# A change to a kernel

A Trainium2 kernel in raw Bass. Each change is traced through the code before it is run; then its result is given, and at the end why.

## The inputs

From the reference program:

~~~python
kernel_name = 'mk_conv_attn_hybrid_d2_conv_nhwc512_r4_5d5030'
~~~

The reference program's inputs, by name, type and shape:

~~~text
x: float32 [4, 16, 16, 128]
L0_conv_ln_g: float32 [128]
L0_conv_ln_b: float32 [128]
L0_conv_wq: float32 [128, 128]
L0_conv_bq: float32 [128]
L0_conv_wv: float32 [128, 128]
L0_conv_bv: float32 [128]
L0_conv_dw_w: float32 [128, 1, 7, 7]
L0_conv_dw_b: float32 [128]
L0_conv_pw_w: float32 [2, 128, 1, 1]
L0_conv_mq_w: float32 [128, 128]
L0_conv_mq_b: float32 [128]
L0_conv_mk_w: float32 [128, 128]
L0_conv_mk_b: float32 [128]
L0_conv_mv_w: float32 [128, 128]
L0_conv_mv_b: float32 [128]
L0_conv_mo_w: float32 [128, 128]
L0_conv_mo_b: float32 [128]
L0_conv_mlp_w: float32 [128, 128]
L0_conv_mlp_b: float32 [128]
L1_attn_w_qkv: float32 [384, 128]
L1_attn_w_proj: float32 [128, 128]
L1_attn_b_proj: float32 [128]
L1_ffn_Wq: float32 [512, 128]
L1_ffn_bq: float32 [512]
L1_ffn_ln_g: float32 [64]
L1_ffn_ln_b: float32 [64]
L1_ffn_keys0: float32 [64, 32]
L1_ffn_keys1: float32 [64, 32]
L1_ffn_expert_down: float32 [4096, 128]
L1_ffn_expert_up: float32 [4096, 128]
~~~

## The kernel

This version passes the check below. Parts that the changes do not touch are left out, as marked.

~~~python
from contextlib import ExitStack
import concourse.bass as bass
from concourse import mybir
ALU = mybir.AluOpType
ACT = mybir.ActivationFunctionType
X = mybir.AxisListType.X
F32 = mybir.dt.float32
F16 = mybir.dt.float16
BF16 = mybir.dt.bfloat16
U16 = mybir.dt.uint16
P = 128
B = 4
SIDE = 16
C = 128
NT = 2
N = NT * P
H = 8
DH = C // H
# ... lines 19 to 23 left out
TOP = 16
NK = 64
QD = 64
E = 128
# ... lines 28 to 31 left out
LO = 4
HI = E // LO
CONV_DVE = 4
FOLDED = 4
FILL = 2
# ... lines 37 to 53 stand in the diff
FRONT_JOBS = {
    "A1a": ["qimg", "qT"], "A1b": ["qhT"],
    "A2d": ["offs"],
    "A3a": ["WT"], "A3b": ["interp"], "A3c": ["vT"],
    "A4": ["kh", "vh"],
    "F5a": ["S0_0", "S0_1"], "F5c": ["P0_0", "P0_1"],
    "F6a": ["O0"], "F6b": ["aT"], "F6c": ["msa"],
    "F7a": ["zT"], "F7b": ["mlp"],
    "F8a": ["tT"], "F8b": ["k1", "q1"], "F8c": ["v1"],
# ... lines 63 to 65 left out
    "F10a": ["P1_0", "P1_1", "P1_2", "P1_3"], "F10b": ["P1_4", "P1_5", "P1_6", "P1_7"],
    "F11a": ["O1"], "F11t": ["OT"], "F11b": ["a1T"], "F11c": ["proj"],
    "F12": ["fT"],
}
EXPERT_JOBS = {
    "NS": ["keys"],
    "N0a": ["Q0"], "N0h": ["Q1"],
    "N0b": ["qsT0"], "N0c": ["S2_00", "S2_01"], "N0d": ["qsT1"], "N0e": ["S2_10", "S2_11"], "N0f": ["norm0"], "N0g": ["norm1"],
    "N3a": ["wT", "eT"], "N3h": ["wT1", "eT1"],
    "N4": ["I"],
    "N5a": ["G0"], "N5b": ["G1"],
    "N6a": ["Y"], "N6b": ["YT"],
}
ORDERS = {
    "tensor": """A1a.0 A1b.0 A2d.0 A3a.0 A3b.0 A3c.0 A4.0 F5a.0 A1a.1 A1b.1 F5c.0 F6a.0 W.0 NS.0 F6b.0 F6c.0 F7a.0 F7b.0
        F8a.0 W.1 W.2 F8b.0 F9b.0 F9a.0 A2d.1 F9c.0 A3a.1 A3b.1 A3c.1 A4.1 W.3 W.4 F9d.0 F8c.0 F10a.0 F10b.0
        F11a.0 W.5 F11t.0 F5a.1 F11b.0 F11c.0 A1a.2 F5c.1 F12.0 N0a.0 F6a.1 N0h.0 F6b.1 N0b.0 F6c.1 N0c.0 N0f.0
        N0d.0 F7a.1 F7b.1 N0e.0 F8a.1 F8b.1 N0g.0 F9b.1 F9a.1 A1b.2 F9c.1 A2d.2 F8c.1 A3a.2 F9d.1 A3b.2 A3c.2
        F10a.1 F10b.1 F11a.1 A4.2 W.6 W.7 F11t.1 F5a.2 F11b.1 F11c.1 N3a.0 N4.0 F5c.2 F12.1 N0a.1 N0h.1 W.8
        F6a.2 A1a.3 W.9 F6b.2 N0b.1 F6c.2 N0c.1 N0d.1 N0f.1 N5a.0 F7a.2 N0e.1 F7b.2 N5b.0 F8a.2 F8b.2 A2d.3
        F9b.2 F9a.2 F9c.2 N0g.1 F8c.2 N6a.0 A1b.3 F9d.2 A3a.3 F10a.2 A3b.3 F10b.2 A3c.3 F11a.2 N4.1 A4.3 F11t.2
        F5a.3 F11b.2 N6b.0 F11c.2 N3a.1 F5c.3 F12.2 N0a.2 N0h.2 F6a.3 F6b.3 N0b.2 F6c.3 N0c.2 N0f.2 N5a.1 N5b.1
        F7a.3 N0d.2 F7b.3 N0e.2 N0g.2 F8a.3 F8b.3 F9b.3 F9a.3 F9c.3 N6a.1 F9d.3 N4.2 F10a.3 F10b.3 F8c.3 F11a.3
        F11t.3 W.10 W.11 N6b.1 F11b.3 F11c.3 W.12 N3a.2 W.13 W.14 W.15 W.16 F12.3 N0a.3 N0h.3 N0b.3 N0c.3 N0f.3
        N0d.3 N0g.3 N0e.3 N5a.2 W.17 N5b.2 W.18 N4.3 N6a.2 N6b.2 N3a.3 N3h.3 N5a.3 N5b.3 N6a.3 N6b.3""".split(),
# ... lines 91 to 101 stand in the diff
        N2a.0 N0g.0 F8b.1 F9b.1 F9a.1 F9c.1 N2b.0 F9d.1 N2d.0 N2c.0 N2e.0 N2f.0 F11a.1 F5a.2 A0a.3 F11c.1 N3a.0
        N3b.0 N0a.1 F6a.2 N0h.1 N0b.1 N0d.1 F6c.2 N1_0.1 N1_1.1 N0f.1 N1_2.1 F7b.2 N2a.1 A2c.3 N5a.0 N2b.1 N5b.0
        F8b.2 F9b.2 F9a.2 F9c.2 N2c.1 N0g.1 F9d.2 N1_3.1 N2d.1 N2e.1 F11a.2 N2f.1 F5a.3 N6b.0 F11c.2 N3a.1 N0a.2
        N0h.2 A3a.1 F6a.3 N0b.2 N3b.1 A3a.2 N1_0.2 N0d.2 F6c.3 N0f.2 A3a.3 N1_1.2 N5a.1 N2a.2 N5b.1 F7b.3 N1_2.2
        F8b.3 N2b.2 N0g.2 F9b.3 F9a.3 F9c.3 N2c.2 F9d.3 N1_3.2 N2d.2 N2e.2 N2f.2 F11a.3 N6b.1 F11c.3 N3a.2 N0a.3
        N0h.3 N0b.3 N3b.2 N0d.3 N1_0.3 N1_1.3 N0f.3 N1_2.3 N1_3.3 N0g.3 N5a.2 N5b.2 N2a.3 N2d.3 N2b.3 N2c.3
        N6b.2 N2e.3 N2f.3 N3a.3 N3b.3 N3h.3 N3i.3 N5a.3 N5b.3 N6b.3""".split(),
    "gpsimd": """A2b.0 F8b.0 F8b.1 A3a.0 A0a.0 A0b.0 A2a.0 A4.0 A0a.1 A2b2.0 A2a2.0 A0b.1 NS.0 A2a.1 F8b.2 A2a2.1 F6c.0
        A2b.1 F8b.3 F7b.0 A2b2.1 A3a.1 A4.1 A0a.2 A0b.2 F11c.0 N0a.0 N0h.0 A2a.2 F6c.1 A2a2.2 A2b.2 A2b2.2 N0f.0
        F7b.1 N2a.0 N0g.0 A3a.2 N2d.0 N2c.0 A4.2 N2f.0 F11c.1 A0a.3 A0b.3 N0a.1 N0h.1 A2a.3 F6c.2 A2a2.3 A2b.3
        N0f.1 A2b2.3 F7b.2 N2a.1 A3a.3 N0g.1 N2d.1 A4.3 N2c.1 N2f.1 F11c.2 N0a.2 N0h.2 F6c.3 N0f.2 F7b.3 N2a.2
        N2c.2 N0g.2 N2d.2 N2f.2 F11c.3 N0a.3 N0h.3 N0f.3 N0g.3 N2a.3 N2d.3 N2c.3 N2f.3""".split(),
# ... lines 114 to 138 left out
VEC = {n: i for i, n in enumerate(["lng", "lnb", "bq", "bv", "dwb", "mqb", "mkb"])}
def offsets(parts):
    out, at = {}, 0
# ... lines 142 to 145 left out
def build(nc, x_in, wa_in, wb_in, ws_in, rows_in, out):
# ... lines 147 to 152 left out
    with ctx:
        def sb(name, shape, dt=F32):
            return ctx.enter_context(nc.sbuf_tensor(name, [P] + list(shape), dt))
        def sem(name):
            return ctx.enter_context(nc.semaphore(name))
# ... lines 158 to 164 left out
        def A(n):
            at, k = offA[n]
            return wa[:, at:at + k]
        def Bw(n):
            at, k = offB[n]
            return wb[:, at:at + k]
        def Sw(n):
            at, k = offS[n]
            return ws[:, at:at + k]
        def vec(n):
            at = offA["vecs"][0] + VEC[n]
# ... lines 176 to 226 left out
        selM = sb("selM", [NT * H])
        bias = sb("bias", [NT * H, 2, SEG])
        PT1 = sb("PT1", [H, 2, N])
        PT0 = sb("PT0", [4, N])
# ... lines 231 to 237 stand in the diff
        queries = sb("queries", [NT, H * QD])
        sq = qn = queries
        sqT = queries[:, :, :].rearrange("p t (c n) -> p t c n", c=4)
        qsT = sb("qsT", [NT, 4, P])
        ssq = sb("ssq", [NT, 2, H])
        qrstd = sb("qrstd", [NT, H])
        nrm = sb("nrm", [NT * 2 * H])
        inv = sb("inv", [NT * 2 * H])
        vraw = sb("vraw", [NT * H, 2, TOP])
        v16 = sb("v16", [NT * H, 2, TOP])
# ... lines 248 to 259 stand in the diff
        we = weights[:, 0:2 * NT * H * CELLS].rearrange("p (a g c) -> p a g c", a=2, g=NT * H)
        R = weights[:, :].bitcast(F16).rearrange("p (s l n) -> p s l n", s=2, l=LO)
        masked = sb("masked", [2 * NT * H * CELLS])
# ... lines 263 to 269 stand in the diff
        YTs = W2[:, :, :].rearrange("p s n -> p (s n)")[:, 0:2 * N].bitcast(F32)
        outs = eT[:, 0, :].bitcast(F32).rearrange("p (t c) -> p t c", t=NT)
        kss = sb("kss", [3, 4])
        wmean = sb("wmean", [2, H])
        WqC = Bw("Wq")
        rpart = onehot[:, 0:NR].bitcast(BF16)
# ... lines 276 to 283 left out
        def row3(n):
            at, k = offR[n]
            return rows3[0:3, at:at + k]
# ... lines 287 to 316 left out
        qvar_ready = sem("qvar_ready")
        qrstd_ready = sem("qrstd_ready")
        sqT_ready = sem("sqT_ready")
        inv_ready = sem("inv_ready")
# ... lines 321 to 332 stand in the diff
        out_stored = sem("out_stored")
        dve_chain = sem("dve_chain")
        act_chain = sem("act_chain")
        pool_chain = sem("pool_chain")
        def full(eng, job, b):
            k, n = jobs[job, b]
            eng.wait_ge(bank_full[k], n)
            return psum[k]
        def freed(ins, job, b):
            ins.then_inc(bank_free[jobs[job, b][0]], 1)
        def read_out(eng, job, b):
            k, n = jobs[job, b]
            eng.wait_ge(bank_free[k], n)
        def chained(eng, semaphore):
            count = [0]
            def link(ins):
                count[0] += 1
                ins.then_inc(semaphore, 1)
                eng.wait_ge(semaphore, count[0])
# ... lines 352 to 361 left out
        def conv_rows(eng, first, last):
            dw = A("dw").rearrange("p (a b) -> p a b", a=KS)
            tv = taps[:, :, :].rearrange("p (a b) (y x) -> p y x a b", a=KS, y=G8)
            for ky in range(first, last):
                for kx in range(0, KS, 2):
                    n = min(2, KS - kx)
                    q = qpad[:, ky:ky + 15:2, kx:kx + 16].rearrange("p y (x r) -> p y x r", r=2)[:, :, :, 0:n]
                    ins = eng.tensor_tensor(tv[:, :, :, ky, kx:kx + n], q,
                                            dw[:, ky, kx:kx + n].unsqueeze(1).unsqueeze(1).broadcast_to(
                                                [P, G8, G8, n]), ALU.mult)
            return ins
        def sampling_weights(eng, unit, link, b):
            n = slice(0, NP_)
            read_out(eng, "offs", b)
            link(unit.tensor_tensor(crd[n, 0, :], tanh_[n, :], A("refs")[n, :], ALU.add))
            link(unit.tensor_scalar(crd[n, 1, :], crd[n, 0, :], 1.0, 4.0, ALU.add, ALU.mult))
            link(unit.tensor_scalar(crd[n, 2, :], crd[n, 1, :], 1.0, 0.5 * (SIDE - 1), ALU.add, ALU.mult))
            link(unit.tensor_tensor(hatw[n, 0, :, :], A("iota")[n, :].unsqueeze(1).broadcast_to([NP_, 2, SIDE]),
                                 crd[n, 2, :].unsqueeze(2).broadcast_to([NP_, 2, SIDE]), ALU.subtract))
            link(unit.tensor_scalar(hatw[n, 1, :, :], hatw[n, 0, :, :], 0.0, None, ALU.max))
            link(unit.tensor_scalar(hatw[n, 2, :, :], hatw[n, 0, :, :], 0.0, None, ALU.min))
            link(unit.tensor_tensor(hatw[n, 1, :, :], hatw[n, 2, :, :], hatw[n, 1, :, :], ALU.subtract))
            link(unit.tensor_scalar(hatw[n, 2, :, :], hatw[n, 1, :, :], 1.0, 0.0, ALU.add, ALU.max))
            unit.tensor_tensor(Wp[n, :, :], hatw[n, 2, 1, :].unsqueeze(2).broadcast_to([NP_, SIDE, SIDE]),
                            hatw[n, 2, 0, :].unsqueeze(1).broadcast_to([NP_, SIDE, SIDE]),
                            ALU.mult).then_inc(hatw_ready, 1)
        def first_halves(b):
            return list(range(NT)) if b < B - 1 else [0]
        def part(ap, halves):
            return ap if len(halves) == NT else ap.rearrange("p (c t n) -> p c t n", c=NCH, t=NT)[:, :, halves[0], :]
# ... lines 392 to 402 stand in the diff
        def _(sp):
            sp.dma_start(x_sb[:, 0, :, :], x_in[0]).then_inc(x_loaded[0], 16)
            sp.dma_start(wa[:, :], wa_in).then_inc(wa_loaded, 16)
            sp.dma_start(bq_row[0:1, :], rows_in[0:1, 0:C]).then_inc(bq_loaded, 16)
# ... lines 407 to 416 left out
        def _(pe):
# ... lines 418 to 424 left out
            def bias_rows(o, n):
                mm(o[:, 0:N], ones3[0:3, :], row3(n).unsqueeze(1).broadcast_to([3, NT, C]), start=True, stop=False)
            def transposes(job, b, pairs):
                o = take(job, b)
                for at, src in pairs:
                    k, m = src.shape
                    last = nc.tensor.transpose(o[0:m, at:at + k], src, ident[0:k, 0:k])
                done(last, job, b)
            mm = nc.tensor.matmul
            def W(k):
                if k == 0:
                    pe.wait_ge(preset, 1)
                for _ in range(FILL):
                    mm(psum[7][:, :], ones3[:, :], ones3[:, :].unsqueeze(1).broadcast_to([P, 4, P]), start=True, stop=True)
# ... lines 439 to 453 left out
            def A1b(b):
# ... lines 455 to 461 left out
            def A3a(b):
# ... lines 463 to 465 left out
            def A3b(b):
# ... lines 467 to 471 left out
            def A3c(b):
# ... lines 473 to 478 left out
            def A4(b):
# ... lines 480 to 495 left out
            def F5c(b):
                banks = [take(f"P0_{j}", b) for j in range(2)]
                for t in range(NT):
                    read_out(pe, f"S0_{t}", b)
                    for hp in range(4):
                        at = (hp % 2) * N + t * P
# ... lines 502 to 504 left out
            def F6a(b):
# ... lines 506 to 509 left out
                for t in range(NT):
                    for hp in range(4):
                        at = (t * H + 2 * hp) * (DH + 1)
# ... lines 513 to 553 left out
            def F8c(b):
# ... lines 555 to 588 left out
            def F10a(b):
                read_out(pe, "bT", b)
                weights_of(b, 0)
            def F10b(b):
# ... lines 593 to 613 left out
            def F11t(b):
                read_out(pe, "O1", b)
                transposes("OT", b, [(t * N + j * P, OT[:, j, t * P:t * P + P]) for t in range(NT) for j in range(2)])
            def F11b(b):
# ... lines 618 to 627 left out
            def F12(b):
# ... lines 629 to 633 left out
            def query(b, t):
                o = take(f"Q{t}", b)
                mm(o[:, :], ones3[0:3, :], row3("fbq"), start=True, stop=False)
                if t == 0:
                    read_out(pe, "fT", b)
                done(mm(o[:, :], fT[:, b % 2, t * P:t * P + P], WqC[:, :], start=False, stop=True), f"Q{t}", b)
            def N0a(b):
# ... lines 641 to 644 left out
            def N0h(b):
# ... lines 646 to 649 left out
            def key_scores(b, t):
                read_out(pe, f"qsT{t}", b)
                for j in range(2):
                    o = take(f"S2_{t}{j}", b)
                    for i in range(2):
                        last = mm(o[:, i * 256:i * 256 + 256], qsT[:, t, 2 * j + i, :], KB[:, :],
                                  start=True, stop=True)
                    done(last, f"S2_{t}{j}", b)
            def N0b(b):
                query_transposes(b, 0)
            def N0c(b):
# ... lines 661 to 663 left out
            def N0d(b):
                query_transposes(b, 1)
            def N0e(b):
                key_scores(b, 1)
            def norms(b, t):
                pe.wait_ge(sqT_ready, NT * b + t + 1)
                o = take(f"norm{t}", b)
                for c in range(4):
                    last = mm(o[:, 4 * c:4 * c + 4], sqT[:, t, c, :], Bw("hm32"), start=True, stop=True)
                done(last, f"norm{t}", b)
            def N0f(b):
                norms(b, 0)
            def N0g(b):
# ... lines 677 to 683 stand in the diff
            def N3a(b):
                slot_transposes(b, first_halves(b), "T")
            def N3h(b):
                slot_transposes(b, [1], "T1")
# ... lines 688 to 694 stand in the diff
                        last = mm(o[HI * q:HI * q + HI, lo * 64:lo * 64 + 64], down[:, lo, :], fq[:, q],
                                  start=True, stop=True)
                done(last, "I", b)
            def N5a(b):
                pe.wait_ge(onehot_dve_ready, b + 1)
                scatter(b, 0)
            def N5b(b):
                if b == B - 1:
# ... lines 703 to 715 stand in the diff
                if b == 0:
                    pe.wait_ge(up_ready, 1)
# ... lines 718 to 724 stand in the diff
            def N6b(b):
                read_out(pe, "Y", b)
                transposes("YT", b, [(t * P, YTs[:, t * P:t * P + P]) for t in range(NT)])
            do = {"W": W, "A1a": A1a, "A1b": A1b, "A2d": A2d, "A3a": A3a, "A3b": A3b, "A3c": A3c, "A4": A4, "F5a": F5a,
                  "F5c": F5c, "F6a": F6a, "F6b": F6b, "F6c": F6c, "F7a": F7a, "F7b": F7b, "F8a":
                  F8a, "F8b": F8b, "F8c": F8c, "F9a": F9a, "F9b": F9b, "F9c": F9c, "F9d": F9d, "F10a": F10a,
                  "F10b": F10b, "F11a": F11a, "F11t": F11t, "F11b": F11b, "F11c": F11c, "F12": F12, "NS": NS,
                  "N0a": N0a, "N0h": N0h, "N0b": N0b, "N0c": N0c, "N0d": N0d, "N0e": N0e, "N0f": N0f, "N0g": N0g, "N3a": N3a, "N3h": N3h, "N4": N4, "N5a": N5a, "N5b": N5b, "N6a": N6a, "N6b": N6b}
# ... lines 733 to 736 left out
        def _(ac):
            fn = nc.scalar.activation
            link = chained(ac, act_chain)
            def normalized(k, src, b):
                ac.wait_ge(rstd_ready[k], b + 1)
                for t in range(NT):
                    last = fn(hat[:, k, t, :], src[:, t, :], ACT.Identity, scale=rstd[:, k, t:t + 1],
# ... lines 744 to 748 left out
            def A1a(b):
# ... lines 750 to 755 left out
                freed(fn(inner, o[:, 0:N].rearrange("p (a b) -> p a b", b=SIDE), ACT.Identity), "qimg", b)
                o = full(ac, "qT", b)
                freed(fn(qT[:, :].rearrange("p (c s) -> p s c", s=2),
                         o[:, 0:N].rearrange("p (s c) -> p s c", s=2), ACT.Identity, bias=vec("bq")), "qT", b)
            def A1b(b):
                o = full(ac, "qhT", b)
                freed(fn(qhT[:, b % 2, :], o[:, 0:N], ACT.Identity, bias=vec("mqb")), "qhT", b)
            def A2c(b):
                ac.wait_ge(conv_ready, b + 1)
                fn(osb[:, :], conv[:, :], ACT.Gelu, bias=vec("dwb")).then_inc(osb_ready, 1)
# ... lines 766 to 768 left out
            def A3a(b):
                o = full(ac, "WT", b)
                freed(fn(WTs[:, :, :], o[:, 0:NT * NP_].rearrange("p (s n) -> p s n", s=NT), ACT.Identity), "WT", b)
            def A3b(b):
                o = full(ac, "interp", b)
                freed(fn(ips[0:NP_, :], o[0:NP_, 0:C], ACT.Identity), "interp", b)
            def A3c(b):
# ... lines 776 to 778 left out
            def A4(b):
# ... lines 780 to 787 left out
            def F5b(b):
# ... lines 789 to 798 left out
            def F5c(b):
# ... lines 800 to 828 left out
            def F8c(b):
# ... lines 830 to 838 left out
            def F10a(b):
                weights_of(b, range(0, H // 2))
            def F10b(b):
# ... lines 842 to 847 left out
            def F11t(b):
                o = full(ac, "O1", b)
                freed(fn(OT[:, :, :], o[:, :].rearrange("p (j n) -> p j n", j=2), ACT.Identity), "O1", b)
            def F11b(b):
                o = full(ac, "a1T", b)
                freed(fn(attT[:, 1, :], o[:, 0:N], ACT.Identity), "a1T", b)
            def F12(b):
                normalized(3, t1[:, b % 2, :, :], b)
                stored(ac, b, 2)
                o = full(ac, "fT", b)
                freed(fn(fT[:, b % 2, :], o[:, 0:N], ACT.Identity), "fT", b)
            def squares(b, t):
# ... lines 860 to 862 left out
                fn(sq[:, t, :], o[:, :], ACT.Square).then_inc(sq_ready, 1)
            def N0a(b):
                squares(b, 0)
            def N0h(b):
                squares(b, 1)
            def gain_and_bias(b, t):
                o = full(ac, f"qsT{t}", b)
                freed(fn(qsT[:, t, :, :], o[:, :].rearrange("p (c n) -> p c n", c=4), ACT.Identity,
                         scale=Bw("fln")[:, 0:1], bias=Bw("fln")[:, 1:2]), f"qsT{t}", b)
                read_out(ac, f"qsT{t}", b)
                fn(sqT[:, t, :, :], qsT[:, t, :, :], ACT.Square).then_inc(sqT_ready, 1)
            def key_scores(b, t):
                if b >= 1:
                    ac.wait_ge(i16_ready, NT * (b - 1) + t + 1)
                for j in range(2):
                    o = full(ac, f"S2_{t}{j}", b)
                    freed(fn(S[:, t, 8 * j:8 * j + 8, :], o[:, :].rearrange("p (l e) -> p l e", e=NK),
                             ACT.Identity), f"S2_{t}{j}", b)
            def N0b(b):
                gain_and_bias(b, 0)
            def N0c(b):
                key_scores(b, 0)
            def N0d(b):
                gain_and_bias(b, 1)
            def N0e(b):
                key_scores(b, 1)
            def experts_and_exponentials(b, t):
# ... lines 890 to 903 stand in the diff
                o = full(ac, "e" + job, b)
                freed(fn(part(eT[0:KC, 0, :], halves), part(o[0:KC, :], halves), ACT.Copy), "e" + job, b)
            def N3a(b):
                if b >= 1:
# ... lines 908 to 911 left out
            def N3h(b):
                slot_copies(b, [1], "T1")
            def N4(b):
                if b >= 1:
                    read_out(ac, "G1", b - 1)
                o = full(ac, "I", b)
                for q in range(4):
                    r = slice(HI * q, HI * q + HI)
                    last = fn(act[r, :, :, q, :].rearrange("p t g l -> p (t g) l"),
                              o[r, 0:4 * 64].rearrange("p (l n) -> p n l", l=LO), ACT.Gelu)
                freed(last, "I", b)
            def N6a(b):
                o = full(ac, "Y", b)
                freed(fn(YTs[:, :], o[:, 0:N], ACT.Identity), "Y", b)
# ... lines 926 to 932 stand in the diff
                    do[s](b)
        @block.vector
        def _(dve):
            v = nc.vector
            link = chained(dve, dve_chain)
            def statistics(k, src):
                for t in range(NT):
                    last = v.bn_stats(stats[:, k, t, :], src[:, t, :])
# ... lines 941 to 944 left out
                v.tensor_scalar(negmean[:, k, :], mv[:, k, :, 0], -1.0, None, ALU.mult)
                v.tensor_scalar(veps[:, k, :], mv[:, k, :, 1], LN_EPS, None, ALU.add).then_inc(var_ready[k], 1)
# ... lines 947 to 950 left out
            def A2c(b):
# ... lines 952 to 957 left out
                v.tensor_reduce(conv[:, :], taps[:, 0:n, :].rearrange("p k n -> p n k"), X,
                                ALU.add).then_inc(conv_ready, 1)
            def A3a(b):
# ... lines 961 to 969 left out
            def normalize(job, k, b, step):
# ... lines 971 to 983 left out
            def F7b(b):
                read_out(dve, "mlp", b)
                v.tensor_tensor(t0[:, b % 2, :, :], gl[:, :, :], z[:, :, :], ALU.add).then_inc(t0_ready, 1)
                dve.wait_ge(t0_ready, b + 1)
                statistics(2, t0[:, b % 2, :, :])
            def F8b(b):
                read_out(dve, "k1", b)
                link(v.tensor_reduce(cent[:, :, :], kE[:, :, :].rearrange("p j (s n) -> p j s n", n=SEG), X, ALU.add))
                v.tensor_tensor(centBD[:, :, :].rearrange("p (j h) s -> p j h s", j=2),
                                cent[:, :, :].unsqueeze(2).broadcast_to([P, 2, 4, SEG]),
                                Bw("hm32").unsqueeze(1).unsqueeze(3).broadcast_to([P, 2, 4, SEG]),
                                ALU.mult).then_inc(centbd_ready, 1)
# ... lines 996 to 1012 left out
            def F9c(b):
# ... lines 1014 to 1018 left out
                v.tensor_tensor(bias[:, :, 1, :], pen[:, :, :],
                                selM[:, :].unsqueeze(2).broadcast_to([P, NT * H, SEG]),
                                ALU.subtract).then_inc(bias_ready, 1)
# ... lines 1022 to 1046 left out
            def NS(b):
# ... lines 1048 to 1055 left out
                v.tensor_tensor(kn[k, :].rearrange("p (a d) -> p a d", a=4),
                                keys[k, :].rearrange("p (a d) -> p a d", a=4),
                                kss[k, 2, :].unsqueeze(2).broadcast_to([NK, 4, 32]), ALU.mult).then_inc(kn_ready, 1)
# ... lines 1059 to 1076 left out
            def variances(b, t):
                dve.wait_ge(sq_ready, NT * b + t + 1)
                link(v.tensor_reduce(ssq[:, t, 0, :], sq[:, t, :].rearrange("p (h q) -> p h q", h=H), X, ALU.add))
                v.tensor_scalar(ssq[:, t, 1, :], ssq[:, t, 0, :], 1.0 / QD, LN_EPS, ALU.mult,
                                ALU.add).then_inc(qvar_ready, 1)
# ... lines 1082 to 1088 left out
            def N0a(b):
                variances(b, 0)
            def N0h(b):
                variances(b, 1)
            def N0b(b):
                normalized_queries(b, 0)
            def N0d(b):
# ... lines 1096 to 1116 left out
            def norms(b, t):
                n = slice(t * 2 * H, t * 2 * H + 2 * H)
# ... lines 1119 to 1132 left out
            def sums(b, t):
                n, h = slice(t * 2 * H, t * 2 * H + 2 * H), slice(t * H, t * H + H)
                dve.wait_ge(inv_ready, NT * b + t + 1)
                dve.wait_ge(i16_ready, NT * b + t + 1)
                v.tensor_tensor(v16[:, h, :, :].rearrange("p g a k -> p (g a) k"),
                                vraw[:, h, :, :].rearrange("p g a k -> p (g a) k"),
                                inv[:, n].unsqueeze(2).broadcast_to([P, 2 * H, TOP]),
                                ALU.mult).then_inc(v16_ready, 1)
                dve.wait_ge(v16_ready, NT * b + t + 1)
                for i0, r, c, at in CELL_BLOCKS:
# ... lines 1143 to 1149 stand in the diff
                link(last)
                for g in range(t * H, t * H + H):
                    last = v.match_replace(dst[:, g, :], c8[:, g, i, :], src[:, g, :], MARK)
# ... lines 1153 to 1158 stand in the diff
                    candm[:, h, :].rearrange("p g c -> p (g c)").unsqueeze(1).broadcast_to([P, 2, H * CELLS]), MARK,
                    we[:, :, h, :].rearrange("p a g c -> p a (g c)"), ALU.is_equal, ALU.mult))
                link(v.tensor_reduce(zs[:, 0, h], wem[:, 0, h, :], X, ALU.add))
                v.reciprocal(zs[:, 1, h], zs[:, 0, h]).then_inc(wem_ready, 1)
            def N2a(b):
                sums(b, 0)
                mark(b, 0, 0, cand, candx)
            def N2b(b):
                mark(b, 0, 1, candx, candm)
# ... lines 1168 to 1173 stand in the diff
                sums(b, 1)
                mark(b, 1, 0, cand, candx)
            def N2e(b):
                mark(b, 1, 1, candx, candm)
            def N2f(b):
                chosen(b, 1)
            def slot_rows(b, halves, job):
                n = b + halves[-1] if b == B - 1 else b
                read_out(dve, "e" + job, b)
                v.tensor_scalar(part(eT[0:KC, 1, :], halves), part(eT[0:KC, 0, :], halves), LO - 1, None, ALU.bitwise_and)
                v.tensor_scalar(part(eT[0:KC, 2, :], halves), part(eT[0:KC, 0, :], halves), E - LO, None,
# ... lines 1185 to 1187 left out
                freed(v.scalar_tensor_tensor(part(W2[0:KC, 1, :], halves), part(o[0:KC, :], halves), W_SCALE,
                                             part(W2[0:KC, 0, :], halves), ALU.mult, ALU.subtract), "w" + job, b)
                dve.wait_ge(eT_ready, n + 1)
                for lo in range(LO):
                    last = v.tensor_scalar(part(lom[0:KC, lo, :], halves), part(eT[0:KC, 1, :], halves), float(lo), None,
                                           ALU.is_equal)
                link(last)
                read_out(dve, "w" + job, b)
                for lo in range(LO):
                    if len(halves) == NT:
                        v.tensor_tensor(R[0:KC, :, lo, :], W2[0:KC, :, :],
                                        lom[0:KC, lo, :].unsqueeze(1).broadcast_to([KC, 2, NCH * N]), ALU.mult)
                    else:
                        for s in range(2):
                            v.tensor_tensor(part(R[0:KC, s, lo, :], halves), part(W2[0:KC, s, :], halves),
                                            part(lom[0:KC, lo, :], halves), ALU.mult)
            def N3a(b):
                if b >= 1:
                    full(dve, "G1", b - 1)
                slot_rows(b, first_halves(b), "T")
            def N3h(b):
                slot_rows(b, [1], "T1")
            def N3b(b):
                for hi in range(HI):
# ... lines 1212 to 1247 left out
        def _(pool):
            g_ = nc.gpsimd
# ... lines 1250 to 1261 left out
            g_.memset(vA[:, :, :, DH:DH + 1], 1.0).then_inc(preset, 1)
            pool.wait_ge(preset, 1)
            def inverse_root(k, b):
                pool.wait_ge(var_ready[k], b + 1)
                link(g_.tensor_tensor(rstd[:, k, :], veps[:, k, :], mhalf[:, 0:NT], ALU.pow))
                g_.tensor_tensor(shift[:, k, :], negmean[:, k, :], rstd[:, k, :], ALU.mult).then_inc(rstd_ready[k], 1)
# ... lines 1268 to 1270 left out
            def A0b(b):
# ... lines 1272 to 1276 left out
                g_.tensor_tensor(xln[:, :, :], xln[:, :, :],
                                 A("lnb").unsqueeze(1).broadcast_to([P, NT, C]), ALU.add).then_inc(xln_ready, 1)
            def A2a(b):
# ... lines 1280 to 1282 left out
                if b == 0:
                    conv_rows(g_, CONV_DVE, KS).then_inc(taps_pool_ready, 1)
# ... lines 1285 to 1302 left out
            def A3a(b):
                if b >= 1:
                    sampling_weights(pool, g_, link, b)
            def A4(b):
                read_out(pool, "kh", b)
                g_.tensor_tensor(kBD0[:, b % 2, :, :], khT[:, :].unsqueeze(1).broadcast_to([P, H, NP_]),
                                hm.unsqueeze(2).broadcast_to([P, H, NP_]), ALU.mult).then_inc(kbd0_ready, 1)
# ... lines 1310 to 1315 left out
            def NS(b):
                k = slice(0, NK)
                pool.wait_ge(kss_ready, 1)
                g_.tensor_tensor(kss[k, 2, :], kss[k, 1, :], mhalf[k, 0:4], ALU.pow).then_inc(kinv_ready, 1)
                pool.wait_ge(ws_loaded, 16)
                g_.tensor_copy(ident16[:, :], ident)
                g_.tensor_copy(Epat16[:, :], Sw("Epat"))
                g_.tensor_scalar(up[:, :, :].rearrange("p l c -> p (l c)"), Sw("upR"), 1.0 / W_SCALE, None,
                                 ALU.mult).then_inc(up_ready, 1)
            def query_roots(b, t):
                pool.wait_ge(qvar_ready, NT * b + t + 1)
                g_.tensor_tensor(qrstd[:, t, :], ssq[:, t, 1, :], mhalf[:, 0:H], ALU.pow).then_inc(qrstd_ready, 1)
            def N0a(b):
                query_roots(b, 0)
            def N0h(b):
                query_roots(b, 1)
            def inverse_norms(b, t):
                n = slice(t * 2 * H, t * 2 * H + 2 * H)
                read_out(pool, f"norm{t}", b)
                g_.tensor_tensor(inv[:, n], nrm[:, n], mhalf[:, 0:2 * H], ALU.pow).then_inc(inv_ready, 1)
            def N0f(b):
                inverse_norms(b, 0)
            def N0g(b):
# ... lines 1339 to 1368 stand in the diff
                if b >= 1:
                    full(pool, "G1", b - 1)
                    read_out(pool, "G1", b - 1)
                cells(b, 0)
            def N2c(b):
                if b >= 1:
                    read_out(pool, "eT", b - 1)
# ... lines 1376 to 1381 left out
            do = {"A0a": A0a, "A0b": A0b, "A2a": A2a, "A2a2": A2a2, "A2b": A2b, "A2b2": A2b2, "A3a": A3a, "A4": A4, "F6c": F6c, "F7b": F7b,
                  "F11c": F11c, "NS": NS, "N0a": N0a, "N0h": N0h, "N0f": N0f, "N0g": N0g, "N2a":
# ... lines 1384 to 1387 left out
def kernel(**inputs):
# ... lines 1389 to 1393 left out
    def bc(v, n=P):
        return np.broadcast_to(v.reshape(1, -1), (n, v.size))
# ... lines 1396 to 1443 left out
~~~

## The check

Each version is built for the chip and then run in the instruction-level simulator with its race detector on. The run must end, and the outputs must be finite and agree with the reference within bounds. A version can fail by a data race, a semaphore race, a deadlock, NaN or inf, wrong values, a read of memory that it has not written, or a refusal by the build. The simulator fills memory that was never written with NaN and refuses most reads of bytes that still belong to an earlier tile.

## Change 1, to the kernel above

~~~diff
--- before.py
+++ after.py
@@ -37,17 +37,8 @@
 W_SCALE = 2.0 ** 15
 CELL_BLOCKS = [(0, 1, 16, 0), (1, 1, 8, 16), (2, 2, 5, 24), (4, 4, 3, 34), (8, 8, 1, 46)]
 CELLS = 54
-SLOT_SUMS = [
-    (1, 1, 1, 53, -1, 8),
-    (9, 9, 1, 43, -3, 4),
-    (13, 13, 1, 29, -5, 2),
-    (15, 15, 1, 16, -5, 1),
-    (16, 18, 1, 44, -3, 4),
-    (20, 22, 1, 30, -5, 2),
-    (22, 27, 1, 36, -5, 2),
-]
-SLOT_COPIES = [(0, 0, 1, 1), (24, 17, 9, 2), (26, 32, 1, 1)]
-SLOTS = 27
+SLOT_SUMS = [(1, 8, 53, -1), (9, 4, 43, -3), (18, 4, 44, -3), (13, 2, 32, 4)]
+SLOTS = 32
 HC = 4
 KC = HC * SLOTS
 NCH = H // HC
@@ -91,11 +82,11 @@
     "scalar": """A0b.0 A1a.0 A2c.0 A2d.0 A1b.0 A3a.0 A3b.0 A3c.0 A4.0 A0b.1 F5b.0 A1a.1 A1b.1 F5c.0 F6b.0 F7a.0 F7b.0
         F8a.0 A2c.1 F8b.0 A2d.1 F9a.0 A3a.1 A3b.1 A3c.1 F8c.0 A4.1 F10a.0 F10b.0 A0b.2 F11t.0 F11b.0 F5b.1 F12.0
         F5c.1 N0a.0 N0h.0 F6b.1 N0b.0 N0c.0 A1a.2 F7a.1 N0d.0 F7b.1 N0e.0 F8a.1 F8b.1 N2p.0 A2c.2 F9a.1 A2d.2
-        A3a.2 F8c.1 A3b.2 A1b.2 N2q.0 A3c.2 F10a.1 F10b.1 F11t.1 A4.2 F11b.1 N3a.0 F5b.2 F12.1 F5c.2 N0a.1 N4.0
+        A3a.2 F8c.1 A3b.2 A1b.2 N2q.0 A3c.2 F10a.1 F10b.1 F11t.1 A4.2 F11b.1 N2r.0 N2s.0 N3a.0 F5b.2 F12.1 F5c.2 N0a.1 N4.0
         A0b.3 N0h.1 F6b.2 N0b.1 A1a.3 N0c.1 N0d.1 F7a.2 N0e.1 F7b.2 F8a.2 A2c.3 F8b.2 A2d.3 N2p.1 F9a.2 F8c.2
-        A3a.3 N6a.0 F10a.2 A3b.3 F10b.2 A1b.3 N2q.1 A3c.3 F11t.2 A4.3 F11b.2 F5b.3 N3a.1 F12.2 F5c.3 N0a.2 N0h.2
+        A3a.3 N6a.0 F10a.2 A3b.3 F10b.2 A1b.3 N2q.1 A3c.3 F11t.2 A4.3 F11b.2 F5b.3 N2r.1 N2s.1 N3a.1 F12.2 F5c.3 N0a.2 N0h.2
         F6b.3 N0b.2 N0c.2 N4.1 F7a.3 N0d.2 F7b.3 N0e.2 F8a.3 F8b.3 N2p.2 F9a.3 F10a.3 F10b.3 N6a.1 F8c.3 N2q.2
-        F11t.3 F11b.3 N3a.2 F12.3 N0a.3 N0h.3 N0b.3 N0c.3 N4.2 N0d.3 N0e.3 N6a.2 N2p.3 N2q.3 N3a.3 N3h.3 N4.3
+        F11t.3 F11b.3 N2r.2 N2s.2 N3a.2 F12.3 N0a.3 N0h.3 N0b.3 N0c.3 N4.2 N0d.3 N0e.3 N6a.2 N2p.3 N2q.3 N2r.3 N3a.3 N2s.3 N3h.3 N4.3
         N6a.3""".split(),
     "vector": """A0a.0 A2c.0 A3a.0 NB.0 A0a.1 F5a.0 NS.0 F6a.0 F6c.0 F7b.0 A2c.1 F8b.0 F9b.0 F9a.0 F9c.0 F9d.0 A0a.2
         F11a.0 F5a.1 F11c.0 N0a.0 F6a.1 N0b.0 N0h.0 F6c.1 N0d.0 N1_0.0 N1_1.0 N1_2.0 N0f.0 F7b.1 N1_3.0 A2c.2
@@ -231,7 +222,7 @@
         t1 = sb("t1", [2, NT, C])
         fT = sb("fT", [2, N])
         onehot = sb("onehot", [HI * NCH * N], F16)
-        OH = onehot[:, :].rearrange("p (n q v g) -> p n q v g", n=NCH * NT, q=4, v=HI)
+        OH = onehot[:, :].rearrange("p (n a q v i) -> p n a q v i", n=NCH * NT, a=8, q=4, v=HI)
         early = onehot[:, :].bitcast(F32)
         S = sb("S", [NT, 2 * H, NK])
         Sx = sb("Sx", [H, NK])
@@ -248,12 +239,10 @@
         i16 = sb("i16", [NT * H, 2, TOP], U16)
         act = sb("act", [NT, 32, 4, LO])
         if_ = sb("if", [NT * H, 2, TOP])
-        ab = sb("ab", [NT * H, 2, TOP])
-        dv = ab
         cands = sb("cands", [2 * NT * H * CELLS])
         cand, candx = (cands[:, i * NT * H * CELLS:(i + 1) * NT * H * CELLS].rearrange(
             "p (g c) -> p g c", g=NT * H) for i in range(2))
-        candm = cand
+        candm = sb("candm", [NT * H, CELLS])
         lom = cands[:, 0:LO * NCH * N // 2].bitcast(F16).rearrange("p (l n) -> p l n", l=LO)
         c8 = sb("c8", [NT * H, 2, 8])
         weights = sb("weights", [LO * NCH * N])
@@ -263,7 +252,7 @@
         prod = masked[:, 0:NT * 32 * 4 * LO].rearrange("p (t g e) -> p t g e", t=NT, g=32)
         wem = masked[:, 0:2 * NT * H * CELLS].rearrange("p (a g c) -> p a g c", a=2, g=NT * H)
         zs = sb("zs", [2, NT * H])
-        slots = sb("slots", [2, NT * H, SLOTS])
+        es = sb("es", [NT * H, SLOTS])
         wn = sb("wn", [NT * H, SLOTS])
         W2 = sb("W2", [2, NCH * N], F16)
         eT = sb("eT", [3, NCH * N], U16)
@@ -321,12 +310,14 @@
         rows3_ready = sem("rows3_ready")
         v16_ready = sem("v16_ready")
         i16_ready = sem("i16_ready")
-        dv_ready = sem("dv_ready")
-        ab_ready = sem("ab_ready")
+        cand_ready = sem("cand_ready")
+        exp_ready = sem("exp_ready")
         if_ready = sem("if_ready")
         we_ready = sem("we_ready")
         wem_ready = sem("wem_ready")
+        merged_ready = sem("merged_ready")
         slots_ready = sem("slots_ready")
+        es_ready = sem("es_ready")
         eT_ready = sem("eT_ready")
         onehot_dve_ready = sem("onehot_dve_ready")
         out_ready = sem("out_ready")
@@ -392,11 +383,11 @@
         def masks(unit, hi, halves):
             e = eT[0:KC, 2, :]
             if len(halves) == NT:
-                return unit.tensor_scalar(OH[0:KC, :, :, hi, :], e.rearrange("p (n q g) -> p n q g", n=NCH * NT, q=4),
-                                          float(LO * hi), None, ALU.is_equal)
+                return unit.tensor_scalar(OH[0:KC, :, :, :, hi, :].rearrange("p n a q i -> p (n a q) i"),
+                                          e.rearrange("p (m i) -> p m i", i=4), float(LO * hi), None, ALU.is_equal)
             t = halves[0]
-            return unit.tensor_scalar(OH[0:KC, t:NCH * NT:NT, :, hi, :],
-                                      e.rearrange("p (n q g) -> p n q g", n=NCH * NT, q=4)[:, t:NCH * NT:NT],
+            return unit.tensor_scalar(OH[0:KC, t:NCH * NT:NT, :, :, hi, :].rearrange("p n a q i -> p n (a q) i"),
+                                      e.rearrange("p (n m i) -> p n m i", n=NCH * NT, i=4)[:, t:NCH * NT:NT],
                                       float(LO * hi), None, ALU.is_equal)
         block = ctx.enter_context(nc.Block())
         @block.sync
@@ -677,7 +668,8 @@
                 norms(b, 1)
             def slot_transposes(b, halves, job):
                 pe.wait_ge(slots_ready, NT * b + halves[-1] + 1)
-                for kind, src in (("w", wn[:, :, :]), ("e", slots[:, 1, :, :])):
+                pe.wait_ge(es_ready, NT * b + halves[-1] + 1)
+                for kind, src in (("w", wn[:, :, :]), ("e", es[:, :, :])):
                     transposes(kind + job, b, [
                         ((c * NT + t) * P, src[:, t * H + c * HC:t * H + (c + 1) * HC, :].rearrange("p h s -> p (h s)"))
                         for c in range(NCH) for t in halves])
@@ -688,7 +680,7 @@
             def N4(b):
                 p = b % 2
                 down = Bw("down").rearrange("p (l m) -> p l m", l=LO)
-                fq = fT[:, p, :].rearrange("p (t q g) -> p q t g", t=NT, q=4)
+                fq = fT[:, p, :].rearrange("p (m q i) -> p q m i", q=4, i=4)
                 o = take("I", b)
                 for q in range(4):
                     for lo in range(LO):
@@ -703,13 +695,14 @@
                     pe.wait_ge(onehot_dve_ready, b + 2)
                 scatter(b, 1)
             def scatter(b, t):
-                OHv = OH[0:KC, :, :, :, :].rearrange("p n q v g -> p n g (q v)")
-                Rv = R[0:KC, :, :, :].rearrange("p s l (c t q g) -> p c t g s q l", c=NCH, t=NT, g=32)
+                OHv = OH[0:KC, :, :, :, :, :].rearrange("p n a q v i -> p n a i (q v)")
+                Rv = R[0:KC, :, :, :].rearrange("p s l (c t a q i) -> p c t a i s q l", c=NCH, t=NT, a=8, q=4)
                 o = take(f"G{t}", b)
                 for g in range(32):
                     for c in range(NCH):
                         for s in range(2):
-                            last = mm(o[:, g * 16:g * 16 + 16], OHv[:, c * NT + t, g], Rv[:, c, t, g, s],
+                            last = mm(o[:, g * 16:g * 16 + 16], OHv[:, c * NT + t, g // 4, g % 4],
+                                      Rv[:, c, t, g // 4, g % 4, s],
                                       start=(c == 0 and s == 0), stop=(c == NCH - 1 and s == 1))
                 done(last, f"G{t}", b)
             def N6a(b):
@@ -718,7 +711,7 @@
                 for t in range(NT):
                     read_out(pe, f"G{t}", b)
                 o = take("Y", b)
-                pv = prod[:, :, :, :].rearrange("p t g (q l) -> p l t q g", q=4)
+                pv = prod[:, :, :, :].rearrange("p t (a i) (q l) -> p l (t a) q i", i=4, q=4)
                 for lo in range(LO):
                     last = mm(o[:, 0:N], up[:, lo, :], pv[:, lo], start=(lo == 0), stop=(lo == LO - 1))
                 done(last, "Y", b)
@@ -890,14 +883,24 @@
                 h = slice(t * H, t * H + H)
                 ac.wait_ge(i16_ready, NT * b + t + 1)
                 fn(if_[:, h, :, :], i16[:, h, :, :], ACT.Copy).then_inc(if_ready, 1)
-                ac.wait_ge(dv_ready, NT * b + t + 1)
-                fn(ab[:, h, :, :], dv[:, h, :, :], ACT.Exp).then_inc(ab_ready, 1)
+                ac.wait_ge(cand_ready, NT * b + t + 1)
+                fn(we[:, 0, h, :], cand[:, h, :], ACT.Exp).then_inc(exp_ready, 1)
             def N2p(b):
                 if b >= 1:
-                    read_out(ac, "G1", b - 1)
+                    full(ac, "G1", b - 1)
                 experts_and_exponentials(b, 0)
             def N2q(b):
                 experts_and_exponentials(b, 1)
+            def expert_slots(b, t):
+                h = slice(t * H, t * H + H)
+                if b >= 1:
+                    full(ac, "eT", b - 1)
+                ac.wait_ge(merged_ready, NT * b + t + 1)
+                fn(es[:, h, :], wem[:, 1, h, 0:SLOTS], ACT.Copy).then_inc(es_ready, 1)
+            def N2r(b):
+                expert_slots(b, 0)
+            def N2s(b):
+                expert_slots(b, 1)
             def slot_copies(b, halves, job):
                 o = full(ac, "w" + job, b)
                 link(fn(part(W2[0:KC, 0, :], halves), part(o[0:KC, :], halves), ACT.Identity, scale=W_SCALE))
@@ -926,7 +929,7 @@
             do = {"A0b": A0b, "A1a": A1a, "A1b": A1b, "A2c": A2c, "A2d": A2d, "A3a": A3a, "A3b": A3b, "A3c":
                   A3c, "A4": A4, "F5b": F5b, "F5c": F5c, "F6b": F6b, "F7a": F7a, "F7b": F7b, "F8a": F8a, "F8b":
                   F8b, "F8c": F8c, "F9a": F9a, "F10a": F10a, "F10b": F10b, "F11t": F11t, "F11b": F11b, "F12": F12, "N0a": N0a,
-                  "N0h": N0h, "N0b": N0b, "N0c": N0c, "N0d": N0d, "N0e": N0e, "N2p": N2p, "N2q": N2q, "N3a":
+                  "N0h": N0h, "N0b": N0b, "N0c": N0c, "N0d": N0d, "N0e": N0e, "N2p": N2p, "N2q": N2q, "N2r": N2r, "N2s": N2s, "N3a":
                   N3a, "N3h": N3h, "N4": N4, "N6a": N6a}
             for s, b in schedule("scalar"):
                 if s in do:
@@ -1143,7 +1146,8 @@
                     last = v.tensor_tensor(cand[:, h, at:at + r * c].rearrange("p g (r c) -> p g r c", r=r),
                                            v16[:, h, 0, i0:i0 + r].unsqueeze(3).broadcast_to([P, H, r, c]),
                                            v16[:, h, 1, 0:c].unsqueeze(2).broadcast_to([P, H, r, c]), ALU.add)
-                link(last)
+                last.then_inc(cand_ready, 1)
+                dve.wait_ge(cand_ready, NT * b + t + 1)
             def mark(b, t, i, src, dst):
                 for g in range(t * H, t * H + H):
                     last = v.max(c8[:, g, i, :], src[:, g, :])
@@ -1153,6 +1157,7 @@
                 link(last)
             def chosen(b, t):
                 h = slice(t * H, t * H + H)
+                dve.wait_ge(exp_ready, NT * b + t + 1)
                 dve.wait_ge(we_ready, NT * b + t + 1)
                 link(v.scalar_tensor_tensor(
                     wem[:, :, h, :].rearrange("p a g c -> p a (g c)"),
@@ -1168,6 +1173,7 @@
             def N2c(b):
                 if b >= 1:
                     dve.wait_ge(slots_ready, NT * b)
+                    dve.wait_ge(es_ready, NT * b)
                     full(dve, "Y", b - 1)
                 chosen(b, 0)
             def N2d(b):
@@ -1339,30 +1345,23 @@
                 inverse_norms(b, 1)
             def cells(b, t):
                 h = slice(t * H, t * H + H)
-                pool.wait_ge(v16_ready, NT * b + t + 1)
-                vv = v16[:, h, :, :].rearrange("p g a k -> p (g a) k")
-                g_.tensor_tensor(dv[:, h, :, :].rearrange("p g a k -> p (g a) k"), vv,
-                                 vv[:, :, 0:1].broadcast_to([P, 2 * H, TOP]), ALU.subtract).then_inc(dv_ready, 1)
-                for s, (src, ready, op) in enumerate(((ab, ab_ready, ALU.mult), (if_, if_ready, ALU.add))):
-                    pool.wait_ge(ready, NT * b + t + 1)
-                    for i0, r, c, at in CELL_BLOCKS:
-                        last = g_.tensor_tensor(
-                            we[:, s, h, at:at + r * c].rearrange("p g (r c) -> p g r c", r=r),
-                            src[:, h, 0, i0:i0 + r].unsqueeze(3).broadcast_to([P, H, r, c]),
-                            src[:, h, 1, 0:c].unsqueeze(2).broadcast_to([P, H, r, c]), op)
+                pool.wait_ge(if_ready, NT * b + t + 1)
+                for i0, r, c, at in CELL_BLOCKS:
+                    last = g_.tensor_tensor(
+                        we[:, 1, h, at:at + r * c].rearrange("p g (r c) -> p g r c", r=r),
+                        if_[:, h, 0, i0:i0 + r].unsqueeze(3).broadcast_to([P, H, r, c]),
+                        if_[:, h, 1, 0:c].unsqueeze(2).broadcast_to([P, H, r, c]), ALU.add)
                 last.then_inc(we_ready, 1)
             def merge(b, t):
                 h = slice(t * H, t * H + H)
                 pool.wait_ge(wem_ready, NT * b + t + 1)
-                src, dst = wem[:, :, h, :], slots[:, :, h, :]
-                for at, c, step, n in SLOT_COPIES:
-                    g_.tensor_copy(dst[:, :, :, at:at + n], src[:, :, :, c:c + step * (n - 1) + 1:step])
-                for at, c, step, c2, step2, n in SLOT_SUMS:
-                    end = c2 + step2 * (n - 1) - 1
-                    last = g_.tensor_tensor(dst[:, :, :, at:at + n], src[:, :, :, c:c + n],
-                                            src[:, :, :, c2:end:step2], ALU.add)
-                link(last)
-                g_.tensor_tensor(wn[:, h, :], slots[:, 0, h, :],
+                for at, n, c, step in SLOT_SUMS:
+                    end = c + step * (n - 1) + (1 if step > 0 else -1)
+                    last = g_.tensor_tensor(wem[:, :, h, at:at + n], wem[:, :, h, at:at + n],
+                                            wem[:, :, h, c:end:step], ALU.add)
+                last.then_inc(merged_ready, 1)
+                pool.wait_ge(merged_ready, NT * b + t + 1)
+                g_.tensor_tensor(wn[:, h, :], wem[:, 0, h, 0:SLOTS],
                                  zs[:, 1, h].unsqueeze(2).broadcast_to([P, H, SLOTS]), ALU.mult)\
                     .then_inc(slots_ready, 1)
             def N2a(b):
~~~

### Trace

1. The hunks, in order.
   - `SLOT_SUMS` gets four in-place entries, `SLOT_COPIES` goes, and `SLOTS` becomes 32, so `KC` = 128.
   - The scalar schedule gains N2r and N2s.
   - `OH` has a new axis order (n a q v i).
   - `ab`/`dv` and `slots` go; `candm` and `es` become own tensors; `wn` grows.
   - Semaphores: `dv_ready` and `ab_ready` out; `cand_ready`, `exp_ready`, `merged_ready`, `es_ready` in.
   - `masks`, N4's `fq`, `scatter` and N6a's `pv` are reindexed. `slot_transposes` reads `es` and waits `es_ready`.
   - Scalar: Exp from `cand` into `we[:, 0]`; N2p waits `full` G1; `expert_slots` is new.
   - Vector: `sums` signals `cand_ready`; `chosen` waits `exp_ready`; N2c waits `es_ready`.
   - Pool: `cells` keeps only the index half, and `merge` is in place.

2. Do the slots still hold every selectable cell? Cells are (row, col): 0..15 row 0, 16..23 row 1, 24..33 rows 2 and 3 by 5, 34..45 rows 4 to 7 by 3, 46..53 rows 8 to 15. Entry (1,8,53,-1): end = 45, cells 1..8 add 53..46. Entry (9,4,43,-3): end 33, adding 43,40,37,34. Entry (18,4,44,-3): end 34, adding 44,41,38,35. Entry (13,2,32,4): end 37, adding 32 and 36. Left above 31 are 33 (4x5=20), 39, 42 and 45 (18, 21, 24), which can never be in a top 16. Nothing selectable is lost.

3. Can two merged cells both be chosen? (0,1) with (15,0) needs 2+16-1=17; (0,8) with (8,0) 17; (0,12) with (4,0) 17; (1,2) with (7,1) 6+16-4=18; (1,5) with (4,1) 12+10-4=18; (0,13) with (3,3) 14+16-4=26; (0,14) with (4,2) 15+15-3=27. All exceed 16, so one addend is always zero.

4. Does in-place merging on Pool read something it has altered? Writes go to 1..8, 9..12, 18..21, 13..14; added cells are all 32 or more and never written. The read-modify elements are the same elements. Each core serves its own partitions in sequence, so the last instruction's completion covers the earlier ones, and `merged_ready` is then waited before `wn` reads `wem`.

5. Shapes with KC = 128. A transpose source is [128, 4*32=128], output `o[0:128, at:at+128]`, with at up to 384, ending at 512 fp32, one bank. Contraction is 128 partitions, legal. `OH` has 4*8*4*32*4 = 16384 elements, equal to 32*2*256.

6. Do the new index orders agree? Token = 16a+4q+i within half t. `masks`: OH strides n 4096, a 512, q 128 merge; source m = 32n+4a+q matches. The half form selects n = t, t+2 on both sides. In `scatter`, q stride 128 and v stride 4 with 32 values merge into 128 columns; R is taken at c, t, a=g//4, i=g%4. N4: m = 8t+a, column 4m+i = 32t+4a+i = 32t+g, what `act` expects. N6a: t stride 512 and a stride 64 times 8 merge; the output order (t a) q i is token order. For g = 0, 17, 31 the pairs (a,i) are (0,0), (4,1), (7,3) throughout. Consistent.

7. Scalar now writes `we[:, 0]`, which aliases `R`. May PE still be reading R of b-1? N2p waits `full(ac, "G1", b - 1)`, PE's completion of the last scatter, and DVE's R writes precede that scatter. The weaker wait also covers `if_`: Pool's read in `cells(b-1)` precedes we_ready, wem_ready, slots_ready, the transposes and G1. Closed.

8. `cand` is read by Exp. Is it overwritten early? `mark` now ends in separate `candm`, and `candx` is the other half of `cands`. The next overwriters are `lom` in N3a and `sums(b+1)`, both after `chosen(b, t)`, which waits `exp_ready` NT*b+t+1. First values 1 and 2, last 7 and 8. DVE overwrites `we` with R only after both waits too. Closed on both sides.

9. `wem` has readers Pool and Scalar. `chosen(b,0)` waits `slots_ready` and `es_ready` at NT*b: 2, 4, 6. What of `prod`, over `masked` floats 0..1023, which covers `wem[:,1]` of t=0 from 864? DVE's N5a waits on G0, downstream of the transposes that waited `es_ready`. For b=3, where N3a waits only 7, DVE's list has N3h.3 before N5a.3, and N3h's data needed 8. Closed.

10. `es` rewriting: N2r waits `full` eT b-1, PE's last read. In batch 3, N2s writes the t=1 rows while the T transposes read t=0 rows, disjoint. First reads of `es` follow its writes by `es_ready`.

11. Deadlock by the lists. Scalar N2r.0/N2s.0 need Pool N2c.0/N2f.0, which need DVE N2c.0/N2f.0, which need Exp from N2p.0/N2q.0, earlier on Scalar. Pool's A4.2 before N2f.0 needs Scalar A4.2, also earlier. For b=1, Pool's A4.3 has Scalar A4.3 earlier. For b=3, N2s.3 stands after N3a.3; PE's N3a.3 needs only 7, from N2r.3, and DVE N2f.3 stands before N3a.3. N2p.3 waits G1 of batch 2, whose PE scatter does not need N2p.3. No cycle. The Pool lines calling `merge` are left out.

12. Semaphore counts: each new semaphore has one producing engine, two increments a batch in t order, and exact waits.

13. Numerics: Exp without subtracting the maximum. The values are normalised scores, the sum is divided out by `zs`, and fp32 has room for moderate exponents. Part of the computation of `kss` is in left-out lines; nothing printed suggests overflow.

14. Space: +3456 `candm`, +2048 `es`, +320 `wn`, -2048 `ab`, -3456 `slots`: net +320 bytes, small. Pool touches only SBUF, and Scalar's copy and Exp are legal.

15. Weighing: no fault was followed to a failure. The riskiest new access is Exp's write of `we[:, 0]` over `R`, closed by `full(ac, "G1", b - 1)`; next is Scalar's read of `wem`, closed by `dve.wait_ge(es_ready, NT * b)`. The remaining doubt is the exponent range and the left-out Pool lines. The forecast is a pass.

Verdict before the run: it passes the check (chance of passing: 86 in 100).

### Result

The version passed the check. It also gave the right result on a Trainium2 chip.

## Why change 1 passed

A near version failed with a data race:

~~~text
RaceCondition: Single-core race (core 0)
READ(weights) without proper synchronization with prior op WRITE(weights) which is Activation instruction #122, but this READ is only synchronized with Activation instructions through #121.
Prior Instruction I-2548 : ACT Activation wait:S[cand_ready]>=2 out=[dt.float32@weights_set+432:[[2048, 128], [1, 432]]] in=[dt.float32@cands_set+432:[[1728, 128], [1, 432]], 0, 1, 0] func=ActivationFunctionType.Exp  update:S[exp_ready]++1
[cut]
~~~

From that version to this one (the hunks that bear on the fault; 5 others are left out):

~~~diff
--- before.py
+++ after.py
@@ -1157,4 +1158,5 @@
             def chosen(b, t):
                 h = slice(t * H, t * H + H)
+                dve.wait_ge(exp_ready, NT * b + t + 1)
                 dve.wait_ge(we_ready, NT * b + t + 1)
                 link(v.scalar_tensor_tensor(
~~~

The place that could most easily have broken is the vector engine's read of `we[:, 0, h, :]` in `chosen`.

Before the change, Pool built both halves of `we`. It waited `ab_ready` from Scalar's Exp, so `we_ready` also implied that the Exp was done. Now Scalar writes the weight half itself with `fn(we[:, 0, h, :], cand[:, h, :], ACT.Exp).then_inc(exp_ready, 1)`. Pool's `cells` waits only `if_ready`, which comes from the copy issued just before that Exp. `we_ready` therefore says nothing about the Exp.

`dve.wait_ge(exp_ready, NT * b + t + 1)` closes this.

The near version lacks that line, and its message fits; the five other hunks between the two versions are not printed. The prior write is Activation #122, the Exp with `S[cand_ready]>=2`, at `weights_set+432`. That is b = 0, t = 1, since 8 x 54 = 432. The read was ordered only through #121, likely the copy into `if_` that Pool's wait covers. The message does not print the reading instruction; the missing wait makes it likely `scalar_tensor_tensor` in `chosen(0, 1)`.

The rule is that a read of what another engine wrote needs a wait reaching its writer. It comes from the message, and the Trainium skill's overview agrees that engines synchronise only through semaphores. The near version on a chip: not run.

The trace in hindsight. The forecast was right. Steps 8 and 11 carry it, but only in part. Step 8 quotes the `exp_ready` wait as a guard against overwriting `cand`. Step 11 uses the Exp as something that `chosen` needs. Neither says that removing `ab_ready` took the Exp out of what `we_ready` implies, and step 15 ranks another access as riskiest.

Recounted: 16384 mask elements, 1024 for `prod`, `wem[:, 1]` from 864, net +320 bytes.

Step 9 leans on the unprinted vector N5a, step 11 on unprinted Pool calls, and step 13 on partly unprinted scales. The simulator pass settles these for this schedule and these inputs. The chip run shows a right result there, not freedom from every race.

To carry over. When a producer moves from one engine to another, list which semaphores used to imply its completion through the old engine, and check that each consumer now waits on the new producer's own increment or on one that implies it.
